# Rescheduling of the row-maximum transposes (nm0, nm1) in the attention step table

A Trainium2 kernel in raw Bass, reviewed for correctness before it was run.

## The reference

~~~python
import numpy as np
import jax
import jax.numpy as jnp
def _softmax(x, axis=-1):
    return jax.nn.softmax(x, axis=axis)
def _gelu(x):
    return jax.nn.gelu(x, approximate=True)
def _silu(x):
    return jax.nn.silu(x)
def _sigmoid(x):
    return jax.nn.sigmoid(x)
def _layernorm(x, axis=-1, eps=1e-05):
    m = jnp.mean(x, axis=axis, keepdims=True)
    v = jnp.var(x, axis=axis, keepdims=True)
    return (x - m) / jnp.sqrt(v + eps)
def _scatter_add(tgt, idx, src, axis=0):
    return tgt.at[idx].add(src)
def _segment_sum(src, seg, n):
    return jax.ops.segment_sum(src, seg, n)
kernel_name = 'mk_early_fusion_d1_tok_img1024_r4_10bf60'
def setup_inputs(seed: int=0):
    np.random.seed(seed)
    _w = jnp.asarray
    def _rec_inputs():
        import jax
        import jax.numpy as jnp
        _rk = jax.random.key(seed)
        x = -0.00150118 + 0.499729 * jax.random.normal(jax.random.fold_in(_rk, 1), (32, 256, 64, 2), jnp.float32)
        txt = 0.00326275 + 2.8086 * jax.random.normal(jax.random.fold_in(_rk, 2), (32, 77, 256), jnp.float32)
        return (x, txt)
    x, txt = _rec_inputs()
    def _L0_tok_setup():
        import jax, jax.numpy as jnp
        import numpy as np
        import math
        H = 256
        N = 64
        CH = 1
        SEQ_L = 256
        key = jax.random.key(seed)
        k1, k2, k3, k4 = jax.random.split(key, 4)
        log_dt = jax.random.uniform(k1, (H,), dtype=jnp.float32, minval=math.log(0.001), maxval=math.log(0.1))
        inv_A_real = jnp.log(0.5 * jnp.ones((H, N), jnp.float32)) + 0.1 * jax.random.normal(k2, (H, N), dtype=jnp.float32)
        A_imag = jnp.broadcast_to(math.pi * jnp.arange(N, dtype=jnp.float32), (H, N)).copy()
        B_ri = jax.random.normal(k3, (H, N, 2), dtype=jnp.float32) * 0.5
        C_ri = jax.random.normal(k4, (CH, H, N, 2), dtype=jnp.float32) * 0.5
        return {'log_dt': log_dt, 'inv_A_real': inv_A_real, 'A_imag': A_imag, 'B_ri': B_ri, 'C_ri': C_ri, 'L': SEQ_L}
    _L0_tok_all = _L0_tok_setup()
    _L0_tok_in = {k: v for k, v in _L0_tok_all.items() if k in ('log_dt', 'inv_A_real', 'A_imag', 'B_ri')}
    del _L0_tok_all
    def _L0_attn_setup():
        import jax, jax.numpy as jnp
        import numpy as np
        N_HEAD = 16
        MASK_PENALTY = 10000.0
        def _split_heads(t, n_head):
            B, S, D = t.shape
            return t.reshape(B, S, n_head, D // n_head).transpose(0, 2, 1, 3)
        key = jax.random.key(seed)
        k1, k2, k3 = jax.random.split(key, 3)
        B, S, D = (2, 512, 256)
        x = jax.random.normal(k1, (B, S, D), dtype=jnp.float32)
        w_attn = jax.random.normal(k2, (D, 3 * D), dtype=jnp.float32) * 0.02
        b_attn = jnp.zeros((3 * D,), dtype=jnp.float32)
        w_proj = jax.random.normal(k3, (D, D), dtype=jnp.float32) * 0.02
        b_proj = jnp.zeros((D,), dtype=jnp.float32)
        return {'x': x, 'w_attn': w_attn, 'b_attn': b_attn, 'w_proj': w_proj, 'b_proj': b_proj}
    _L0_attn_all = _L0_attn_setup()
    _L0_attn_in = {k: v for k, v in _L0_attn_all.items() if k in ('w_attn', 'b_attn', 'w_proj', 'b_proj')}
    del _L0_attn_all
    def _L0_ffn_setup():
        import jax, jax.numpy as jnp
        import numpy as np
        B, S, D, H, E = (64, 256, 256, 64, 8)
        EPS = 1e-05
        key = jax.random.key(seed)
        ks = jax.random.split(key, 8)
        x = jax.random.normal(ks[0], (B, S, D), jnp.float32)
        return {'x': x, 'ln_g': jnp.ones((D,), jnp.float32), 'ln_b': jnp.zeros((D,), jnp.float32), 'bn_g': jnp.ones((D,), jnp.float32), 'bn_b': jnp.zeros((D,), jnp.float32), 'bn_mean': jax.random.normal(ks[1], (D,), jnp.float32) * 0.01, 'bn_var': jnp.ones((D,), jnp.float32), 'Wr': jax.random.normal(ks[2], (D, E), jnp.float32) * 0.02, 'br': jnp.zeros((E,), jnp.float32), 'W_down': jax.random.normal(ks[3], (E, D, H), jnp.float32) * 0.02, 'b_down': jnp.zeros((E, H), jnp.float32), 'W_up': jax.random.normal(ks[4], (E, H, D), jnp.float32) * 0.02, 'b_up': jnp.zeros((E, D), jnp.float32)}
    _L0_ffn_all = _L0_ffn_setup()
    _L0_ffn_in = {k: v for k, v in _L0_ffn_all.items() if k in ('ln_g', 'ln_b', 'bn_g', 'bn_b', 'bn_mean', 'bn_var', 'Wr', 'br', 'W_down', 'b_down', 'W_up', 'b_up')}
    del _L0_ffn_all
    return {'x': x, 'txt': txt, 'L0_tok_log_dt': _L0_tok_in['log_dt'], 'L0_tok_inv_A_real': _L0_tok_in['inv_A_real'], 'L0_tok_A_imag': _L0_tok_in['A_imag'], 'L0_tok_B_ri': _L0_tok_in['B_ri'], 'L0_attn_w_attn': _L0_attn_in['w_attn'], 'L0_attn_b_attn': _L0_attn_in['b_attn'], 'L0_attn_w_proj': _L0_attn_in['w_proj'], 'L0_attn_b_proj': _L0_attn_in['b_proj'], 'L0_ffn_ln_g': _L0_ffn_in['ln_g'], 'L0_ffn_ln_b': _L0_ffn_in['ln_b'], 'L0_ffn_bn_g': _L0_ffn_in['bn_g'], 'L0_ffn_bn_b': _L0_ffn_in['bn_b'], 'L0_ffn_bn_mean': _L0_ffn_in['bn_mean'], 'L0_ffn_bn_var': _L0_ffn_in['bn_var'], 'L0_ffn_Wr': _L0_ffn_in['Wr'], 'L0_ffn_br': _L0_ffn_in['br'], 'L0_ffn_W_down': _L0_ffn_in['W_down'], 'L0_ffn_b_down': _L0_ffn_in['b_down'], 'L0_ffn_W_up': _L0_ffn_in['W_up'], 'L0_ffn_b_up': _L0_ffn_in['b_up']}
def reference(x, txt, L0_tok_log_dt, L0_tok_inv_A_real, L0_tok_A_imag, L0_tok_B_ri, L0_attn_w_attn, L0_attn_b_attn, L0_attn_w_proj, L0_attn_b_proj, L0_ffn_ln_g, L0_ffn_ln_b, L0_ffn_bn_g, L0_ffn_bn_b, L0_ffn_bn_mean, L0_ffn_bn_var, L0_ffn_Wr, L0_ffn_br, L0_ffn_W_down, L0_ffn_b_down, L0_ffn_W_up, L0_ffn_b_up):
    import jax
    import jax.numpy as jnp
    def _L0_tok_ref(log_dt, inv_A_real, A_imag, B_ri, C_ri, L):
        import jax, jax.numpy as jnp
        import numpy as np
        import math
        H = 256
        N = 64
        CH = 1
        SEQ_L = 256
        dt = jnp.exp(log_dt)
        A = -jnp.exp(inv_A_real) + 1j * A_imag
        B = B_ri[..., 0] + 1j * B_ri[..., 1]
        C = C_ri[..., 0] + 1j * C_ri[..., 1]
        dtA = A * dt[:, None]
        dA = (1.0 + dtA / 2) / (1.0 - dtA / 2)
        C_term = C * B[None]
        log_dA = jnp.log(dA)
        V = jnp.exp(log_dA[:, :, None] * jnp.arange(L))
        K = 2.0 * jnp.einsum('chn,hnl->chl', C_term, V).real
        return K.astype(jnp.float32)
    def _L0_attn_ref(x, w_attn, b_attn, w_proj, b_proj):
        import jax, jax.numpy as jnp
        import numpy as np
        N_HEAD = 16
        MASK_PENALTY = 10000.0
        def _split_heads(t, n_head):
            B, S, D = t.shape
            return t.reshape(B, S, n_head, D // n_head).transpose(0, 2, 1, 3)
        B, S, D = x.shape
        qkv = x @ w_attn + b_attn
        q, k, v = jnp.split(qkv, 3, axis=2)
        q = _split_heads(q, N_HEAD)
        k = _split_heads(k, N_HEAD)
        v = _split_heads(v, N_HEAD)
        dh = D // N_HEAD
        w = jnp.einsum('bhqd,bhkd->bhqk', q, k) / jnp.sqrt(jnp.asarray(dh, dtype=q.dtype))
        i = jnp.arange(S)[:, None]
        j = jnp.arange(S)[None, :]
        b = (i >= j).astype(w.dtype)
        w = w * b - MASK_PENALTY * (1.0 - b)
        w = jax.nn.softmax(w, axis=-1)
        a = jnp.einsum('bhqk,bhkd->bhqd', w, v)
        a = a.transpose(0, 2, 1, 3).reshape(B, S, D)
        return a @ w_proj + b_proj
    def _L0_ffn_ref(x, ln_g, ln_b, bn_g, bn_b, bn_mean, bn_var, Wr, br, W_down, b_down, W_up, b_up):
        import jax, jax.numpy as jnp
        import numpy as np
        B, S, D, H, E = (64, 256, 256, 64, 8)
        EPS = 1e-05
        mu = jnp.mean(x, axis=-1, keepdims=True)
        var = jnp.var(x, axis=-1, keepdims=True)
        z = (x - mu) * jax.lax.rsqrt(var + EPS) * ln_g + ln_b
        z_sent = jnp.mean(z, axis=1)
        z_bn = (z_sent - bn_mean) * jax.lax.rsqrt(bn_var + EPS) * bn_g + bn_b
        probs = jax.nn.softmax(z_bn @ Wr + br, axis=-1)
        idx = jnp.argmax(probs, axis=-1)
        gate = jnp.take_along_axis(probs, idx[:, None], axis=1)[:, 0]
        h = jax.nn.relu(jnp.einsum('bsd,bdh->bsh', z, W_down[idx]) + b_down[idx][:, None, :])
        y = jnp.einsum('bsh,bhd->bsd', h, W_up[idx]) + b_up[idx][:, None, :]
        return y * gate[:, None, None]
    h = _L0_tok_ref(L0_tok_log_dt, L0_tok_inv_A_real, L0_tok_A_imag, L0_tok_B_ri, x, 256)
    h = jnp.concatenate([h, txt], axis=1)
    h = h + _L0_attn_ref(_layernorm(h, axis=-1), L0_attn_w_attn, L0_attn_b_attn, L0_attn_w_proj, L0_attn_b_proj)
    h = h + _L0_ffn_ref(_layernorm(h, axis=-1), L0_ffn_ln_g, L0_ffn_ln_b, L0_ffn_bn_g, L0_ffn_bn_b, L0_ffn_bn_mean, L0_ffn_bn_var, L0_ffn_Wr, L0_ffn_br, L0_ffn_W_down, L0_ffn_b_down, L0_ffn_W_up, L0_ffn_b_up)
    return h
_drawn_inputs = setup_inputs
def setup_inputs(seed=0):
    import zlib
    import numpy as np
    out = dict(_drawn_inputs(seed))
    spreads = {'L0_attn_b_attn': (0.0, 0.8),
     'L0_attn_b_proj': (0.0, 0.299),
     'L0_ffn_ln_g': (1.0, 0.6),
     'L0_ffn_ln_b': (0.0, 0.8),
     'L0_ffn_bn_g': (1.0, 0.6),
     'L0_ffn_bn_b': (0.0, 0.8),
     'L0_ffn_bn_var': (1.0, 0.6),
     'L0_ffn_br': (0.0, 0.8),
     'L0_ffn_b_down': (0.0, 0.8),
     'L0_ffn_b_up': (0.0, 0.8)}
    factors = {'L0_attn_w_attn': 8.0,
     'L0_attn_w_proj': 6.175,
     'L0_ffn_bn_mean': 8.0,
     'L0_ffn_Wr': 8.0,
     'L0_ffn_W_down': 8.0,
     'L0_ffn_W_up': 8.0}
    for name, (base, spread) in spreads.items():
        noise = np.random.default_rng([zlib.crc32(name.encode()), seed]).standard_normal(out[name].shape)
        drawn = base * np.exp(spread * noise) if base else spread * noise
        out[name] = jnp.asarray(drawn.astype(out[name].dtype))
    for name, factor in factors.items():
        out[name] = (out[name] * factor).astype(out[name].dtype)
    return out
~~~

## The kernel before

This version passed the check below.

Parts that the change does not touch are left out, as marked.

~~~python
import concourse.bass as bass
from concourse import mybir
from collections import namedtuple
from contextlib import ExitStack
F32 = mybir.dt.float32
F16 = mybir.dt.float16
BF16 = mybir.dt.bfloat16
U32 = mybir.dt.uint32
ALU = mybir.AluOpType
ACT = mybir.ActivationFunctionType
AX = mybir.AxisListType
P = 128
BATCH, HK, NS, D = 32, 256, 64, 256
TXT = 77
SEQ = HK + TXT
SEQP = 3 * P
HEADS, DH = 16, 16
EXPERTS, HID = 8, 64
EPS = 1e-5
CD = D // P
HR = 2 * DH
R3 = 3 * HR
MASKED = -30000.0
EULER = 2.718281828459045
HP = HK // 2
HPC = 16
CHUNKS = HP // HPC
LV = 128
SQUARINGS = 7
QT = [(0, TXT), (TXT, TXT + P), (TXT + P, SEQ)]
KT = [(0, 0), (P, P), (2 * P, 2 * P)]
W0, W1, W2 = SEQ, SEQ - P, SEQ - 2 * P
def build_tokens(nc, x, log_dt, inv_a, a_imag, b_ri, scratch):
# ... lines 34 to 36 left out
    with ctx:
        def sb(name, shape, dt=F32):
            return ctx.enter_context(nc.sbuf_tensor(name, shape, dt))
        def sem(name):
            return ctx.enter_context(nc.semaphore(name))
# ... lines 42 to 66 left out
        tp = ctx.enter_context(nc.psum_tensor("tp", [P, 2, 512], F32))
        kp = [[ctx.enter_context(nc.psum_tensor(f"kp{q}{s}", [P, 4, LV], F32)) for s in range(2)] for q in range(2)]
# ... lines 69 to 91 left out
        LINKS = 1 + 4 * SQUARINGS
# ... lines 93 to 143 left out
                def body(k, m, q):
                    if isinstance(k, int) and k == 0:
                        pool.wait_ge(z_ready, 1)
                    pool.wait_ge(a0_ready, 2 * k + 2)
                    hs = bass.ds(HPC * k, HPC)
                    def zb(z):
                        return z[:, SQUARINGS, hs].unsqueeze(2).broadcast_to([P, HPC, BATCH])
                    src = a[q][:, :, :, 0, :]
                    dst = a[q][:, :, :, 1, :]
                    pool.tensor_tensor(dst[:, 0], src[:, 0], zb(zr), ALU.mult).then_inc(a1_mul, 1)
                    pool.tensor_tensor(dst[:, 1], src[:, 1], zb(zr), ALU.mult).then_inc(a1_mul, 1)
                    if not (isinstance(k, int) and k == 0):
                        pool.wait_ge(a1_ready, k)
                    pool.tensor_tensor(atmp[:, 0], src[:, 1], zb(zi), ALU.mult).then_inc(a1_mul, 1)
                    pool.tensor_tensor(atmp[:, 1], src[:, 0], zb(nzi), ALU.mult).then_inc(a1_mul, 1)
                    pool.wait_ge(a1_mul, 4 * k + 4)
                    pool.tensor_tensor(dst, dst, atmp[:], ALU.add).then_inc(a1_ready, 1)
                chunks(pool, body)
            @block.scalar
            def _(act):
                act.wait_ge(z_link, 2)
                act.copy(bt[:, :, :], tp[:, 0, 256:512].rearrange("p (r h) -> p r h", r=2)).then_inc(bt_ready, 1)
                def take_c(k, q):
                    act.wait_ge(ct_ready, k + 1)
                    if not first(k):
                        act.wait_ge(k_ready, 4 * k - 4)
                    for ri in range(2):
                        act.mul(a[q][:, ri, :, 0, :].rearrange("p h c -> p c h"),
                                tp[:, ri, :].rearrange("p (c h) -> p c h", h=HPC),
                                1.0 - 2.0 * ri).then_inc(a0_ready, 1)
                take_c(0, 0)
                def body(k, m, q):
                    if not last(k):
                        take_c(k + 1, 1 - q)
                    if not first(k):
                        act.wait_ge(hst_out[q], 64 * m)
                    for g in range(4):
                        act.wait_ge(k_ready, 4 * k + g + 1)
                        for par in range(2):
                            rows = slice(64 * par, 64 * par + 64)
                            act.copy(hst[q][rows, 4 * g:4 * g + 4, :], kp[par][g % 2][rows, :, :]).then_inc(k_taken, 1)
                chunks(act, body)
            @block.vector
            def _(dve):
                n = [0]
                def step(ins):
                    n[0] += 1
                    ins.then_inc(link, 1)
                def done():
                    dve.wait_ge(link, n[0])
                dve.wait_ge(pow_done, 2)
                dve.wait_ge(par_in, 64)
                dtb = dt[:].unsqueeze(2).broadcast_to([P, 2, NS])
                step(dve.scalar_tensor_tensor(wr[:], decay[:], -0.5, dtb, ALU.mult, ALU.mult))
                step(dve.scalar_tensor_tensor(wi[:], ai[:], 0.5, dtb, ALU.mult, ALU.mult))
                done()
                step(dve.tensor_scalar(sq[:], wr[:], -1.0, 1.0, ALU.mult, ALU.add))
                step(dve.tensor_tensor(tot[:].rearrange("p (q n) -> p q n", q=2), wi[:], wi[:], ALU.mult))
                done()
                wi2 = tot[:].rearrange("p (q n) -> p q n", q=2)
                step(dve.tensor_tensor(den[:], sq[:], sq[:], ALU.mult))
                step(dve.scalar_tensor_tensor(pre[:, 0], wr[:], 1.0, sq[:], ALU.add, ALU.mult))
                done()
                step(dve.tensor_tensor(den[:], den[:], wi2, ALU.add))
                step(dve.tensor_tensor(pre[:, 0], pre[:, 0], wi2, ALU.subtract))
                done()
                step(dve.reciprocal(den[:], den[:]))
                done()
                dve.tensor_tensor(pre[:, 0], pre[:, 0], den[:], ALU.mult).then_inc(pre_ready, 1)
                dve.scalar_tensor_tensor(pre[:, 1], wi[:], 2.0, den[:], ALU.mult, ALU.mult).then_inc(pre_ready, 1)
                dve.tensor_scalar(pre[:, 2], braw[:, :, :, 0], 2.0, None, ALU.mult).then_inc(pre_ready, 1)
                dve.tensor_scalar(pre[:, 3], braw[:, :, :, 1], 2.0, None, ALU.mult).then_inc(pre_ready, 1)
                dve.wait_ge(pre_t, 1)
                c = 0
                def zstep(ins):
                    ins.then_inc(z_link, 1)
                zstep(dve.tensor_copy(zr[:, 0, :], tp[:, 0, 0:P]))
                zstep(dve.tensor_copy(zi[:, 0, :], tp[:, 0, P:2 * P]))
                c += 2
                for k in range(SQUARINGS):
                    dve.wait_ge(z_link, c)
                    zstep(dve.tensor_tensor(dif[:], zr[:, k], zi[:, k], ALU.subtract))
                    zstep(dve.tensor_tensor(tot[:], zr[:, k], zi[:, k], ALU.add))
                    zstep(dve.scalar_tensor_tensor(zi[:, k + 1], zr[:, k], 2.0, zi[:, k], ALU.mult, ALU.mult))
                    c += 3
                    dve.wait_ge(z_link, c)
                    zstep(dve.tensor_tensor(zr[:, k + 1], dif[:], tot[:], ALU.mult))
                    c += 1
                dve.wait_ge(z_link, c)
                zstep(dve.tensor_scalar(nzi[:], zi[:], -1.0, None, ALU.mult))
                c += 1
                dve.wait_ge(z_link, c)
                dve.tensor_copy(dif[:, 0:1], dt[:, 0:1]).then_inc(z_ready, 1)
                def body(k, m, q):
                    hs = bass.ds(HPC * k, HPC)
                    base = LINKS * k
                    if isinstance(k, int) and k == 0:
                        dve.wait_ge(bt_ready, 1)
                    if not first(k):
                        dve.wait_ge(k_ready, 4 * k - 4)
                    dve.tensor_copy(v[q][:, :, :, 0:1], bt[:, :, hs].unsqueeze(3)).then_inc(v_link, 1)
                    c = 1
                    for s in range(SQUARINGS):
                        w = 1 << s
                        def zb(z):
                            return z[:, s, hs].unsqueeze(2).broadcast_to([P, HPC, w])
                        lo = v[q][:, :, :, 0:w]
                        hi = v[q][:, :, :, w:2 * w]
                        tmp = vtmp[:, :, :, 0:w]
                        dve.wait_ge(v_link, base + c)
                        dve.tensor_tensor(tmp[:, 0], lo[:, 1], zb(nzi), ALU.mult).then_inc(v_link, 1)
                        dve.tensor_tensor(tmp[:, 1], lo[:, 0], zb(zi), ALU.mult).then_inc(v_link, 1)
                        dve.tensor_tensor(hi, lo, z_both(s, hs, w), ALU.mult).then_inc(v_link, 1)
                        c += 3
                        dve.wait_ge(v_link, base + c)
                        ins = dve.tensor_tensor(hi, hi, tmp, ALU.add)
                        c += 1
                        if s == SQUARINGS - 1:
                            ins.then_inc(v_ready, 1)
                            dve.sem_inc(v_link, 1)
                        else:
                            ins.then_inc(v_link, 1)
                def z_both(s, hs, w):
                    return zr[:, s, hs].unsqueeze(1).unsqueeze(3).broadcast_to([P, 2, HPC, w])
                chunks(dve, body)
            @block.tensor
            def _(pe):
                pe.wait_ge(ident_set, 2)
                pe.wait_ge(pre_ready, 4)
                for j in range(4):
                    ins = pe.transpose(tp[:, 0, P * j:P * j + P], pre[:, j].rearrange("p q n -> p (q n)"), ident[:])
                ins.then_inc(pre_t, 1)
                pe.wait_ge(bt_ready, 1)
                pe.wait_ge(z_link, 2)
                def turn_c(k, m, q):
                    pe.wait_ge(xin_in[q], 64 * m + 64)
                    if not (isinstance(k, int) and k == 0):
                        pe.wait_ge(a0_ready, 2 * k)
                    for ri in range(2):
                        for t in range(4):
                            src = xin[q][:, t, :].rearrange("p (f r) -> p r f", r=2)[:, ri, :]
                            ins = pe.transpose(tp[:, ri, P * t:P * t + P], src, ident[:])
                    ins.then_inc(ct_ready, 1)
                turn_c(0, 0, 0)
                def body(k, m, q):
                    if not last(k):
                        turn_c(k + 1, m if q == 0 else m + 1, 1 - q)
                    pe.wait_ge(v_ready, k + 1)
                    pe.wait_ge(a1_ready, k + 1)
                    for g in range(4):
                        if not (isinstance(k, int) and k == 0 and g < 2):
                            pe.wait_ge(k_taken, 8 * k + 2 * g - 2)
                        pe.sem_inc(pe_passed, 1)
                        for h in range(4 * g, 4 * g + 4):
                            for par in range(2):
                                rows = slice(64 * par, 64 * par + 64)
                                for ri in range(2):
                                    ins = pe.matmul(kp[par][g % 2][rows, h % 4, :],
                                                    a[q][rows, ri, h, :, :].rearrange("p i c -> p (i c)"),
                                                    v[q][rows, ri, h, :], start=ri == 0, stop=ri == 1)
                        ins.then_inc(k_ready, 1)
                chunks(pe, body)
STEPS = [
    ["st0", "st1", "sc", ("pv3", -1, 0)],
    ["st0", ("ot0", -1, 1), "st1", ("ot1", -1, 0), "sc", ("ot2", -1, 1), ("v01", 1, 0)],
    ["st0", ("ox0", -1, 1), "st1", ("ox1", -1, 0), "sc", ("fd", -2, 1), ("pv0", 0, 0)],
    ["st0", ("nm1", 0, 1), "st1", ("v2", 1, 0), ("pr01", -1, 1), "sc", ("pr2", -1, 0)],
    ["st0", ("xt0", 2, 1), "st1", ("xt1", 2, 0), "sc", ("fu01", -2, 1), ("pv1", 0, 0)],
    ["st0", ("q0", 2, 1), "st1", ("k0", 2, 0), "sc", ("k1", 2, 1)],
    ["st0", ("zt0", -1, 0), "st1", ("zt1", -1, 1), "sc", ("fu2", -2, 0), ("pv2", 0, 1)],
    ["st0", ("nm0", 1, 0), "st1", ("q1", 2, 1), "sc", ("rt", -1, 0)],
]
SLICES = [x for step in STEPS for x in step if not isinstance(x, str)]
Q_DMAS = 13 * 16
K_DMAS = 12 * 16
ACT_TAKES = ("xt0", "xt1", "q0", "q1", "k0", "k1", "nm0", "nm1", "ox0", "ox1", "zt0", "zt1", "rt", "fd",
             "pv0", "pv1", "pv2", "pv3")
JOBS = 8
PSLOTS = 4
Batch = namedtuple("Batch", "at half par")
def batch(m, e):
    return Batch(2 * m + e, m + e // 2, e % 2)
def live(b):
    return not isinstance(b.at, int) or 0 <= b.at < BATCH
def iterations(eng, body):
    for i in range(-2, 3):
        body(0, i)
    with eng.Fori(1, BATCH // 2 - 2) as m:
        body(m, 1)
        body(m, 2)
    for i in range(BATCH - 3, BATCH + 2):
        body(0, i)
def need(eng, sem, count):
    if not isinstance(count, int) or count > 0:
        eng.wait_ge(sem, count)
def score_job(m, e, j):
    return (batch(m, e + 1), j - 3) if j >= 3 else (batch(m, e), j + 5)
def slice_before(m, e, name):
    k = [x[0] for x in SLICES].index(name)
    bank = SLICES[k][2]
    while True:
        k -= 1
        if k < 0:
            k += len(SLICES)
            e -= 1
        if e < -2 and isinstance(m, int):
            return None
        other, d, its = SLICES[k]
        if its == bank and live(batch(m, e + d)):
            return other, batch(m, e + d)
def build_layer(nc, scratch, txt, w_attn, b_attn, w_proj, b_proj, ln_g, ln_b, bn_g, bn_b, bn_mean, bn_var,
                w_r, b_r, w_down, b_down, w_up, b_up, out):
    ctx = ExitStack()
    with ctx:
        def sb(name, shape, dt=F32):
            return ctx.enter_context(nc.sbuf_tensor(name, shape, dt))
        def sem(name):
            return ctx.enter_context(nc.semaphore(name))
        ident = sb("ident", [P, P])
        ident16 = sb("ident16", [P, P], BF16)
        later = sb("later", [P, P], BF16)
        minus_half = sb("minus_half", [P, 4])
        band = sb("band", [P, 8])
        band2 = sb("band2", [P, 2])
        wa = sb("wa", [P, CD, 3 * D])
        wp = sb("wp", [P, CD, D])
        wrt = sb("wrt", [P, CD, EXPERTS])
        bqk = sb("bqk", [P, 4])
        wah = sb("wah", [P, CD, 3 * D], F16)
        wal = sb("wal", [P, CD, 3 * D], F16)
        bv = sb("bv", [P, HEADS, DH])
        bp = sb("bp", [P, D])
        brt = sb("brt", [P, EXPERTS])
        lng = sb("lng", [P, CD])
        lnb = sb("lnb", [P, CD])
        bng = sb("bng", [P, CD])
        bnb = sb("bnb", [P, CD])
        bnm = sb("bnm", [P, CD])
        bnv = sb("bnv", [P, CD])
        bns = sb("bns", [P, CD])
        bnt = sb("bnt", [P, CD])
        h = sb("h", [P, 3, D])
        stats = sb("stats", [P, 3, 6])
        mv = sb("mv", [P, 3, 2])
        var1 = sb("var1", [P, 3])
        rstd1 = sb("rstd1", [P, 3])
        xn = sb("xn", [P, 3, D])
        xh = sb("xh", [P, CD, SEQ], F16)
        xl = sb("xl", [P, CD, SEQ], F16)
        qh = sb("qh", [P, CD, SEQ], F16)
        ql = sb("ql", [P, CD, SEQ], F16)
        kh = sb("kh", [P, CD, SEQ], F16)
        kl = sb("kl", [P, CD, SEQ], F16)
        qm = [sb(f"qm{q}", [P, JOBS, SEQ], F16) for q in range(2)]
        kp = [sb(f"kp{q}", [R3, JOBS, SEQ], F16) for q in range(2)]
        km = [sb(f"km{q}", [P, HEADS, SEQP], F16) for q in range(2)]
        zero = sb("zero", [2, JOBS // 2, SEQ], F16)
        v = [sb(f"v{q}", [P, 3, HEADS, 2 * DH]) for q in range(2)]
        mx = [sb(f"mx{u}", [P, 3, P]) for u in range(2)]
        pr = [sb(f"pr{s}", [P, 3, W0 + W2]) for s in range(PSLOTS)]
        ot = [sb(f"ot{q}", [P, 4, SEQ]) for q in range(2)]
        rden = sb("rden", [P, 3, HEADS])
        on = sb("on", [P, 3, D])
        ont = sb("ont", [P, CD, SEQ])
        res = sb("res", [P, 3, D])
        h2 = [sb(f"h2{q}", [P, 3, D]) for q in range(2)]
        stats2 = sb("stats2", [P, 3, 6])
        mv2 = sb("mv2", [P, 3, 2])
        var2 = sb("var2", [P, 3])
        rstd2 = sb("rstd2", [P, 3])
        zn = sb("zn", [P, 3, D])
        zt = sb("zt", [P, CD, SEQ])
        zsum = sb("zsum", [P, CD])
        zb = sb("zb", [P, CD])
        logit = sb("logit", [P, EXPERTS])
        top = sb("top", [P, 8])
        topi = sb("topi", [P, 8], U32)
        shifted = sb("shifted", [P, EXPERTS])
        expd = sb("expd", [P, EXPERTS])
        esum = sb("esum", [P, 1])
        gate = sb("gate", [P, 1])
        wd = sb("wd", [P, CD, HID])
        wu = sb("wu", [HID + 1, D])
        bd = sb("bd", [HID, 1])
        hid = sb("hid", [HID + 1, SEQ])
        ob = sb("ob", [P, 3, D])
        st = ctx.enter_context(nc.psum_tensor("st", [P, 3, 512], F32))
        sc = ctx.enter_context(nc.psum_tensor("sc", [P, 3, 512], F32))
        banks = [ctx.enter_context(nc.psum_tensor(f"shared{q}", [P, 512], F32)) for q in range(2)]
        bank_of = {n: banks[q] for n, _, q in SLICES}
        weights_in = sem("weights_in")
        pool_set = sem("pool_set")
        dve_set = sem("dve_set")
        setup_done = sem("setup_done")
        made = {n: sem(f"made_{n}") for n, _, _ in SLICES}
        taken = {n: sem(f"taken_{n}") for n, _, _ in SLICES}
        h_in = sem("h_in")
        stats_ready = sem("stats_ready")
        mv_ready = sem("mv_ready")
        var_ready = sem("var_ready")
        rstd_ready = sem("rstd_ready")
        xn_ready = sem("xn_ready")
        xh_ready = sem("xh_ready")
        qh_ready = sem("qh_ready")
        kh_ready = sem("kh_ready")
        nm_part = sem("nm_part")
        q_placed = [sem(f"q_placed{c}") for c in range(CD)]
        k_placed = sem("k_placed")
        km_ready = sem("km_ready")
        sc_ready = sem("sc_ready")
        mx_ready = sem("mx_ready")
        st_ready = sem("st_ready")
        exp_done = sem("exp_done")
        causal = sem("causal")
        rden_ready = sem("rden_ready")
        res_in = sem("res_in")
        res_ready = sem("res_ready")
        stats2_ready = sem("stats2_ready")
        mv2_ready = sem("mv2_ready")
        var2_ready = sem("var2_ready")
        rstd2_ready = sem("rstd2_ready")
        zn_ready = sem("zn_ready")
        zb_mul = sem("zb_mul")
        zb_ready = sem("zb_ready")
        top_ready = sem("top_ready")
        topi_ready = sem("topi_ready")
        shifted_ready = sem("shifted_ready")
        esum_ready = sem("esum_ready")
        gate_ready = sem("gate_ready")
        expert_in = sem("expert_in")
        stored = sem("stored")
        passed = {n: sem(f"passed_{n}") for n in ("sp", "pool", "dve", "pe")}
        NEED_POOL = 15
        with nc.Block() as block:
            @block.sync
            def _(sp):
# ... lines 480 to 506 left out
                def body(m, e):
                    b = batch(m, e)
                    if live(b):
                        need(sp, taken["pr2"], b.at)
                        sp.sem_inc(passed["sp"], 1)
                        load(res, b, res_in)
# ... lines 513 to 524 left out
                    if live(b):
                        sp.wait_ge(taken["fu2"], b.at + 1)
                        sp.sem_inc(passed["sp"], 1)
                        o = out[bass.ds(b.at, 1), :, :]
# ... lines 529 to 609 left out
            def _(act):
                act.wait_ge(dve_set, 1)
                act.wait_ge(pool_set, NEED_POOL)
                def take(name, b):
                    db = bank_of[name]
                    act.wait_ge(made[name], b.at + 1)
                    if name in ("xt0", "xt1"):
                        act.copy(xh[:, int(name[2]), :], db[:, 0:SEQ]).then_inc(xh_ready, 1)
                    elif name in ("q0", "q1"):
                        c = int(name[1])
                        need(act, q_placed[c], Q_DMAS * b.at)
                        act.activation(qh[:, c, :], db[:, 0:SEQ], ACT.Identity, bias=bqk[:, c:c + 1]).then_inc(qh_ready, 1)
                    elif name in ("k0", "k1"):
                        c = int(name[1])
                        need(act, k_placed, K_DMAS * b.at)
                        act.activation(kh[:, c, :], db[:, 0:SEQ], ACT.Identity, bias=bqk[:, 2 + c:3 + c]).then_inc(kh_ready, 1)
                    elif name in ("nm0", "nm1"):
                        for i in range(4):
                            done = taken[name] if i == 3 else nm_part
                            act.mul(qm[b.par][R3:P, 4 * int(name[2]) + i, :], db[HR * i:HR * i + HR, 0:SEQ], -1.0).then_inc(done, 1)
                    elif name in ("ox0", "ox1"):
                        act.copy(ont[:, int(name[2]), :], db[:, 0:SEQ]).then_inc(taken[name], 1)
                    elif name in ("zt0", "zt1"):
                        c = int(name[2])
                        act.activation(zt[:, c, :], db[:, 0:SEQ], ACT.Identity, bias=lnb[:, c:c + 1], scale=lng[:, c:c + 1],
                                       accum_out=zsum[:, c:c + 1]).then_inc(taken[name], 1)
                    elif name == "rt":
                        act.wait_ge(shifted_ready, b.at + 1)
                        act.activation(expd[:], shifted[:], ACT.Exp, accum_out=esum[:]).then_inc(esum_ready, 1)
                    elif name == "fd":
                        act.activation(hid[0:HID, :], db[0:HID, 0:SEQ], ACT.Relu, bias=bd[:]).then_inc(taken[name], 1)
                    elif name[0:2] == "pv":
# ... lines 642 to 648 left out
                def body(m, e):
                    for j in range(JOBS):
                        order = [x for x in STEPS[j] if x[0:1] != ("nm0",) and x[0:1] != ("nm1",)]
                        order[order.index("st1") + 1:order.index("st1") + 1] = [x for x in STEPS[j] if x not in order]
                        for item in order:
                            if item == "st1" and live(batch(m, e)):
                                exps(batch(m, e), j)
                            elif not isinstance(item, str) and live(batch(m, e + item[1])):
# ... lines 657 to 660 left out
            def _(dve):
# ... lines 662 to 708 left out
                def take(name, b):
                    db = bank_of[name]
                    if name in ("xt0", "xt1"):
                        c = int(name[2])
                        dve.wait_ge(xh_ready, 2 * b.at + c + 1)
                        dve.tensor_tensor(xl[:, c, :], db[:, 0:SEQ], xh[:, c, :], ALU.subtract).then_inc(taken[name], 1)
                    elif name in ("q0", "q1"):
                        c = int(name[1])
                        dve.wait_ge(qh_ready, 2 * b.at + c + 1)
# ... lines 718 to 724 left out
                    elif name == "v01":
                        dve.wait_ge(made[name], b.at + 1)
                        dve.tensor_tensor(v[b.par][:, 0:2, :, 0:DH], db[:].rearrange("p (t h d) -> p t h d", t=2, d=DH),
                                          bv[:].unsqueeze(1).broadcast_to([P, 2, HEADS, DH]), ALU.add).then_inc(taken[name], 1)
                    elif name == "v2":
                        dve.wait_ge(made[name], b.at + 1)
                        dve.tensor_tensor(v[b.par][0:TXT, 2, :, 0:DH], db[0:TXT, 0:D].rearrange("p (h d) -> p h d", d=DH),
                                          bv[0:TXT], ALU.add).then_inc(taken[name], 1)
                    elif name in ("ot0", "ot1", "ot2"):
# ... lines 734 to 739 left out
                        dve.tensor_tensor(on[0:n, t, :].rearrange("p (h d) -> p h d", d=DH), o[:, :, 0:DH],
                                          rden[0:n, t, :].unsqueeze(2).broadcast_to([n, HEADS, DH]), ALU.mult).then_inc(taken[name], 1)
                    elif name == "pr01":
                        dve.wait_ge(res_ready, b.at + 1)
                        dve.wait_ge(made[name], b.at + 1)
                        dve.tensor_tensor(h2[b.par][:, 0:2, :], db[:].rearrange("p (t n) -> p t n", t=2), res[:, 0:2, :],
                                          ALU.add).then_inc(taken[name], 1)
                    elif name == "pr2":
                        dve.wait_ge(made[name], b.at + 1)
                        dve.tensor_tensor(h2[b.par][0:TXT, 2, :], db[0:TXT, 0:D], res[0:TXT, 2, :], ALU.add).then_inc(taken[name], 1)
                        dve.wait_ge(taken["pr01"], b.at + 1)
                        dve.wait_ge(taken["pr2"], b.at + 1)
                        statistics(h2[b.par], stats2, mv2, b, stats2_ready, mv2_ready)
                    elif name == "rt":
                        dve.wait_ge(made[name], b.at + 1)
                        dve.tensor_tensor(logit[:], db[:, 0:EXPERTS], brt[:], ALU.add).then_inc(taken[name], 1)
# ... lines 756 to 762 left out
                    elif name == "fu01":
                        dve.wait_ge(made[name], b.at + 1)
                        need(dve, stored, 32 * b.at)
                        dve.scalar_tensor_tensor(ob[:, 0:2, :], db[:].rearrange("p (t n) -> p t n", t=2), gate[:], h2[b.par][:, 0:2, :],
                                                 ALU.mult, ALU.add).then_inc(taken[name], 1)
                    elif name == "fu2":
                        dve.wait_ge(made[name], b.at + 1)
                        dve.scalar_tensor_tensor(ob[0:TXT, 2, :], db[0:TXT, 0:D], gate[0:TXT], h2[b.par][0:TXT, 2, :],
# ... lines 771 to 777 left out
                def maxima(m, e, j):
# ... lines 779 to 783 left out
                    dve.wait_ge(sc_ready, JOBS * b.at + jb + 1)
                    dve.reduce_max(rows[:, 2, c:c + 2], sc[:, 0:2, 0:W0], AX.X).then_inc(mx_ready, 1)
                    dve.reduce_max(rows[0:TXT, 0, c:c + 2], sc[0:TXT, 0:2, W0:W0 + W2], AX.X).then_inc(mx_ready, 1)
                    dve.reduce_max(rows[:, 1, c:c + 2], sc[:, 2, 0:2 * W1].rearrange("p (a c) -> p a c", a=2),
                                   AX.X).then_inc(mx_ready, 1)
                def body(m, e):
                    for j in range(JOBS):
                        for item in STEPS[j]:
                            if item == "sc":
                                b, pair = (batch(m, e + 1), j - 2) if j >= 2 else (batch(m, e), j + 6)
                                if live(b):
# ... lines 795 to 814 left out
                        if j == 6 and live(b):
                            dve.wait_ge(taken["zt1"], b.at + 1)
                            dve.tensor_tensor(zb[:], zsum[:], bns[:], ALU.mult).then_inc(zb_mul, 1)
                            dve.wait_ge(zb_mul, b.at + 1)
# ... lines 819 to 821 left out
            def _(pe):
# ... lines 823 to 826 left out
                def make(name, b, before):
# ... lines 828 to 830 left out
                    if name in ("xt0", "xt1"):
                        c = int(name[2])
                        pe.wait_ge(xn_ready, 3 * b.at + 3)
                        for t in range(3):
                            ins = pe.transpose(db[:, P * t:P * t + P], xn[:, t, P * c:P * c + P], ident[:])
                    elif name in ("q0", "q1", "k0", "k1"):
                        col = (D if name[0] == "k" else 0) + P * int(name[1])
                        pe.wait_ge(taken["xt1"], b.at + 1)
                        for c in range(CD):
                            for n, (w, x) in enumerate(((wah, xh), (wah, xl), (wal, xh))):
                                ins = pe.matmul(db[:, 0:SEQ], w[:, c, col:col + P], x[:, c, :],
                                                start=c + n == 0, stop=c * n == 2)
                    elif name in ("v01", "v2"):
                        for n, t in enumerate((0, 1) if name == "v01" else (2,)):
                            k = tile(t)
                            for c in range(CD):
                                for i, (x, w) in enumerate(((xh, wah), (xh, wal), (xl, wah))):
                                    ins = pe.matmul(db[0:k.stop - k.start, D * n:D * n + D], x[:, c, k], w[:, c, 2 * D:3 * D],
                                                    start=c + i == 0, stop=c * i == 2)
                    elif name in ("nm0", "nm1"):
                        u = int(name[2])
                        pe.wait_ge(mx_ready, 3 * (JOBS * b.at + 4 * u + 4))
                        for t, (q0, q1) in enumerate(QT):
                            n = q1 - q0
                            ins = pe.transpose(db[:, q0:q1], mx[u][0:n, t, :], ident[0:n, 0:n])
                    elif name in ("ot0", "ot1", "ot2"):
                        k = tile(int(name[2]))
                        pe.wait_ge(taken["pv3"], b.at + 1)
                        for g in range(4):
                            ins = pe.transpose(db[0:k.stop - k.start, P * g:P * g + P], ot[b.par][:, g, k], ident[:])
                    elif name in ("ox0", "ox1"):
                        c = int(name[2])
                        for t in range(3):
                            k = tile(t)
                            n = k.stop - k.start
                            ins = pe.transpose(db[:, k], on[0:n, t, P * c:P * c + P], ident[0:n, 0:n])
                    elif name in ("pr01", "pr2"):
                        pe.wait_ge(taken["ox1"], b.at + 1)
                        for n, t in enumerate((0, 1) if name == "pr01" else (2,)):
                            k = tile(t)
                            for c in range(CD):
                                ins = pe.matmul(db[0:k.stop - k.start, D * n:D * n + D], ont[:, c, k], wp[:, c, :],
                                                start=c == 0, stop=c == CD - 1)
                    elif name in ("zt0", "zt1"):
                        c = int(name[2])
                        pe.wait_ge(zn_ready, 3 * b.at + 3)
                        for t in range(3):
                            k = tile(t)
                            n = k.stop - k.start
                            ins = pe.transpose(db[:, k], zn[0:n, t, P * c:P * c + P], ident[0:n, 0:n])
                    elif name == "rt":
                        pe.wait_ge(zb_ready, b.at + 1)
                        for c in range(CD):
                            ins = pe.matmul(db[:, 0:EXPERTS], zb[:, c:c + 1].broadcast_to([P, P]), wrt[:, c, :],
                                            start=c == 0, stop=c == CD - 1)
                    elif name == "fd":
                        pe.wait_ge(expert_in, 64 * b.at + 64)
                        pe.wait_ge(taken["zt1"], b.at + 1)
                        for c in range(CD):
                            ins = pe.matmul(db[0:HID, 0:SEQ], wd[:, c, :], zt[:, c, :], start=c == 0, stop=c == CD - 1)
                    elif name in ("fu01", "fu2"):
                        pe.wait_ge(taken["fd"], b.at + 1)
                        for n, t in enumerate((0, 1) if name == "fu01" else (2,)):
                            k = tile(t)
                            ins = pe.matmul(db[0:k.stop - k.start, D * n:D * n + D], hid[:, k], wu[:], start=True, stop=True)
                    elif name[0:2] == "pv":
                        g = int(name[2])
                        if g == 0:
                            pe.wait_ge(taken["v2"], b.at + 1)
                        pe.wait_ge(causal, 3 * (JOBS * b.at + 2 * g + 2))
                        pe.sem_inc(passed["pe"], 1)
# ... lines 902 to 919 left out
                def scores(b, j):
# ... lines 921 to 924 left out
                    for a in range(2):
                        hd = 2 * j + a
                        for (q0, q1), o in zip(QT, (sc[0:TXT, a, W0:W0 + W2], sc[:, 2, W1 * a:W1 * a + W1], sc[:, a, 0:W0])):
                            n = q1 - q0
                            pe.matmul(o[:, q0:q1], ident16[:, 0:n], later[:, 0:n], start=True, stop=False, skip_group_check=True)
                            ins = pe.matmul(o, qm[b.par][:, j, q0:q1], km[b.par][:, hd, 0:q1],
                                            start=False, stop=True, skip_group_check=True)
                    ins.then_inc(sc_ready, 1)
                def body(m, e):
                    now = batch(m, e)
                    for j in range(JOBS):
                        for item in STEPS[j]:
                            if item == "sc":
                                b, jb = score_job(m, e, j)
                                if live(b):
# ... lines 940 to 946 left out
_INS = ['x', 'txt', 'L0_tok_log_dt', 'L0_tok_inv_A_real', 'L0_tok_A_imag', 'L0_tok_B_ri', 'L0_attn_w_attn',
# ... lines 948 to 950 left out
def kernel(**inputs):
# ... lines 952 to 957 left out
    for name in _INS:
        a = _np.ascontiguousarray(inputs[name])
        arrays[f"in_{name}_dram"] = a
        args.append(nc.dram_tensor(f"in_{name}_dram", a.shape, _mybir.dt.from_np(a.dtype), kind="ExternalInput").ap())
    out = nc.dram_tensor("out_0_dram", (32, 333, 256), _mybir.dt.float32, kind="ExternalOutput").ap()
    scratch = nc.dram_tensor("token_scratch", (32, 256, 256), _mybir.dt.float32, kind="Internal").ap()
# ... lines 964 to 969 left out
~~~

## The change

The layer is software-pipelined over eight steps per batch, and `STEPS` lists which shared-bank slices run in each step. The change makes the negated row-maximum transposes as soon as their score jobs are issued: `nm1` moves to the end of step 2 and `nm0` to the end of step 6. The gaps left in steps 3 and 7 are closed by moving `v2`, `pr01` and `q1` up. Bank numbers and batch offsets stay the same, and the bank hand-over waits follow from the table through `slice_before`.

~~~diff
--- before.py
+++ after.py
@@ -305,14 +305,14 @@
                 chunks(pe, body)
 STEPS = [
     ["st0", "st1", "sc", ("pv3", -1, 0)],
     ["st0", ("ot0", -1, 1), "st1", ("ot1", -1, 0), "sc", ("ot2", -1, 1), ("v01", 1, 0)],
-    ["st0", ("ox0", -1, 1), "st1", ("ox1", -1, 0), "sc", ("fd", -2, 1), ("pv0", 0, 0)],
-    ["st0", ("nm1", 0, 1), "st1", ("v2", 1, 0), ("pr01", -1, 1), "sc", ("pr2", -1, 0)],
+    ["st0", ("ox0", -1, 1), "st1", ("ox1", -1, 0), "sc", ("fd", -2, 1), ("pv0", 0, 0), ("nm1", 0, 1)],
+    ["st0", ("v2", 1, 0), "st1", ("pr01", -1, 1), "sc", ("pr2", -1, 0)],
     ["st0", ("xt0", 2, 1), "st1", ("xt1", 2, 0), "sc", ("fu01", -2, 1), ("pv1", 0, 0)],
     ["st0", ("q0", 2, 1), "st1", ("k0", 2, 0), "sc", ("k1", 2, 1)],
-    ["st0", ("zt0", -1, 0), "st1", ("zt1", -1, 1), "sc", ("fu2", -2, 0), ("pv2", 0, 1)],
-    ["st0", ("nm0", 1, 0), "st1", ("q1", 2, 1), "sc", ("rt", -1, 0)],
+    ["st0", ("zt0", -1, 0), "st1", ("zt1", -1, 1), "sc", ("fu2", -2, 0), ("pv2", 0, 1), ("nm0", 1, 0)],
+    ["st0", ("q1", 2, 1), "st1", "sc", ("rt", -1, 0)],
 ]
 SLICES = [x for step in STEPS for x in step if not isinstance(x, str)]
 Q_DMAS = 13 * 16
 K_DMAS = 12 * 16
~~~

## The check

The check is the build for the chip, then a run in the instruction-level simulator with its race detector on. The run must end, and the outputs must be finite and agree with the reference within bounds. The ways it can end:

A. it passes
B. a data race: two accesses to the same memory (SBUF, PSUM or DRAM) that nothing orders, a PSUM bank conflict among them
C. a semaphore race: a wait that different increments can meet, or an increment or clear that is not ordered with a wait and can change what the wait sees
D. deadlock or hang: instructions wait on each other for ever, whether the build finds the cycle, the simulator stops, or the run times out
E. NaN or inf turns up in an output or on the way
F. wrong values: finite, but they differ from the reference by more than the check allows
G. a read of memory that was never written or still holds another tile's data, or an access out of bounds
H. the build refuses the kernel: no space, an operand or instruction that the hardware rules do not allow, or a check of the builder such as low-precision accumulation
I. the chip stops the program with an error

## The review, before the run

**Data dependence of the moved slices.** `score_job` gives step 2 job 7 of the current batch and step 6 job 3 of the next batch. `nm1` waits for `mx_ready` at 3·(8b+8), and `nm0` waits for 3·(8b+4). Both now follow the `sc` that supplies their last maxima, so on PE and DVE alone the move is legal.

**Bank order on PE.** `slice_before` recomputes predecessors from the table. `nm1` (bank 1) now follows `fd`, and `nm0` (bank 0) follows `fu2`. `pv0` (bank 0) still follows `ox1`, and `pv2` (bank 1) still follows `zt1`. These waits keep PE from overwriting a bank still being read, so no PSUM conflict is visible.

**Order on ACT, the place of least trust.** ACT does not walk the table as written. It removes `nm0` and `nm1` and puts them back directly behind `st1`, with `order[order.index("st1") + 1:order.index("st1") + 1] = [x for x in STEPS[j] if x not in order]`. Formerly step 3 gave ACT `st0, st1, nm1, v2, …`, with no ACT slice of that step between `st1` and `nm1`. PE had also issued `nm1` before `st1`. Now step 2 reads:

- PE: st0, ox0, st1, ox1, sc, fd, pv0, nm1
- ACT: st0, ox0, st1, **nm1**, ox1, sc, fd, pv0

ACT must therefore take `nm1` before `ox1` and `fd`, while PE makes it after both and after `pv0`.

**Trip by trip.**

- e=0, step 2: `ox1` (batch −1) and `fd` (batch −2) are not live. The bank-0 predecessor of `pv0` is `v01`, which DVE takes. PE reaches `nm1(0)` and ACT takes it, so this trip passes.
- e=1, step 2: `ox1` is batch 0 and live. ACT finishes `exps(…, 2)` and then stops in `act.wait_ge(made[name], b.at + 1)`, that is `made["nm1"]` ≥ 2. Only one increment exists, from batch 0.
- PE issues `ox1(0)` and job 7, skips `fd(-1)`, and comes to `pv0(1)`. `slice_before(0, 1, "pv0")` steps over `fd` (bank 1) and returns `("ox1", batch 0)`. PE waits for `taken["ox1"]` ≥ 1.
- That increment comes only from ACT's `act.copy(ont[...]...).then_inc(taken[name], 1)` for `ox1`, which stands behind `nm1` in ACT's stream.

ACT waits for PE's `nm1`, PE waits for ACT's `ox1`, and neither can advance. ACT's queue is strict FIFO (the Trainium skill, PSUM page), so nothing overtakes. DVE, Pool and SP then run dry behind them.

From e=2 there would be a second cycle, because `nm1` itself needs `taken["fd"]`, which ACT also reaches later. Step 6 has the same shape: ACT takes `nm0` before `zt1`, while PE's `pv2` in bank 1 needs `taken["zt1"]`. The step-2 cycle at e=1 is reached first.

The wait at the head of `make` is in omitted lines, but its `before` argument and `slice_before` leave little else it could be. Without it, `pv0` would overwrite bank 0 unordered with ACT's read of `ox1`.

**Checked and found safe before that point.**

- `nm0(0)` at e=−1 and `nm0(1)` at e=0 write different `qm` halves, each for the first time. In step 6 of those trips `zt1` is not live, so ACT passes.
- `pv0` needs `causal` for jobs 0 and 1, whose exponentials ACT issued in steps 0 and 1.
- `v2`, `pr01` and `q1` keep their relative order within their banks and on their takers.
- Per-batch increment counts of `made`, `taken`, `nm_part` and `mx_ready` are unchanged.
- Shapes, dtypes, allocations and numerics are untouched, and the token stage is unaffected.

Chances: A 3%, B 2%, C 1%, D 92%, E 0.5%, F 0.5%, G 0.5%, H 0.3%, I 0.2%.

Forecast: D.

## The result

The version deadlocked.

~~~text
DeadlockException: Deadlock detected!
simulate(): machine quiescent with 12 timeline(s) still parked — deadlock:
  core 0 I-1776: parked on SemWait { wait: SyncWait { sync_type: semaphore, id: 168, ant_name: Some("taken_pr2"), wait_mode: sem_ge_imm, wait_value: Some(1), wait_reg: None }, receive_overhead_ns: 0 }
  core 0 I-2494: parked on SemWait { wait: SyncWait { sync_type: semaphore, id: 200, ant_name: Some("exp_done"), wait_mode: sem_ge_imm, wait_value: Some(24), wait_reg: None }, receive_overhead_ns: 8 }
  core 0 I-3104: parked on SemWait { wait: SyncWait { sync_type: semaphore, id: 138, ant_name: Some("made_nm1"), wait_mode: sem_ge_imm, wait_value: Some(2), wait_reg: None }, receive_overhead_ns: 8 }
  core 0 I-3105: parked on DeviceAcquire { device: Engine { engine: Activation, component: WAIT_STAGE }, role: OTHER, parts: DeviceParts { mask: 65535, mode: 0 } }
  core 0 I-3106: parked on DeviceAcquire { device: Engine { engine: Activation, component: WAIT_STAGE }, role: OTHER, parts: DeviceParts { mask: 65535, mode: 0 } }
  core 0 I-3107: parked on DeviceAcquire { device: Engine { engine: Activation, component: WAIT_STAGE }, role: OTHER, parts: DeviceParts { mask: 65535, mode: 0 } }
  core 0 I-3109: parked on DeviceAcquire { device: Engine { engine: Activation, component: WAIT_STAGE }, role: OTHER, parts: DeviceParts { mask: 65535, mode: 0 } }
  core 0 I-3111: parked on DeviceAcquire { device: Engine { engine: Activation, component: WAIT_STAGE }, role: OTHER, parts: DeviceParts { mask: 65535, mode: 0 } }
  core 0 I-3113: parked on DeviceAcquire { device: Engine { engine: Activation, component: WAIT_STAGE }, role: OTHER, parts: DeviceParts { mask: 65535, mode: 0 } }
  core 0 I-3936: parked on SemWait { wait: SyncWait { sync_type: semaphore, id: 139, ant_name: Some("made_v2"), wait_mode: sem_ge_imm, wait_value: Some(3), wait_reg: None }, receive_overhead_ns: 7 }
  core 0 I-3938: parked on DeviceAcquire { device: Engine { engine: DVE, component: WAIT_STAGE }, role: OTHER, parts: DeviceParts { mask: 65535, mode: 0 } }
  core 0 I-5494: parked on SemWait { wait: SyncWait { sync_type: semaphore, id: 162, ant_name: Some("taken_ox1"), wait_mode: sem_ge_imm, wait_value: Some(1), wait_reg: None }, receive_overhead_ns: 12 }
  Core 0: PE waits for ACT, ACT waits for PE.
  The program has branches, so an instruction said to be still to come may never run.
[cut]
~~~

## The repair

A later version passed the same check. Against the failing version:

~~~diff
--- before.py
+++ after.py
@@ -642,21 +642,19 @@
                         act.copy(ot[b.par][:, int(name[2]), :], db[:, 0:SEQ]).then_inc(taken[name], 1)
                 def exps(b, j):
                     p = pr[j % PSLOTS]
                     act.wait_ge(st_ready, JOBS * b.at + j + 1)
                     need(act, made[f"pv{(j - 4) % JOBS // 2}"], b.at + (1 if j >= 4 else 0))
                     act.activation(p[:, 0:2, :], st[:, 0:2, 0:W0 + W2], ACT.Exp).then_inc(exp_done, 1)
                     act.activation(p[:, 2, :], st[:, 2, 0:2 * W1], ACT.Exp).then_inc(exp_done, 1)
                 def body(m, e):
                     for j in range(JOBS):
-                        order = [x for x in STEPS[j] if x[0:1] != ("nm0",) and x[0:1] != ("nm1",)]
-                        order[order.index("st1") + 1:order.index("st1") + 1] = [x for x in STEPS[j] if x not in order]
-                        for item in order:
+                        for item in STEPS[j]:
                             if item == "st1" and live(batch(m, e)):
                                 exps(batch(m, e), j)
                             elif not isinstance(item, str) and live(batch(m, e + item[1])):
                                 if item[0] in ACT_TAKES:
                                     take(item[0], batch(m, e + item[1]))
                 iterations(act, body)
             @block.vector
             def _(dve):
                 for q in range(2):
~~~

## Why

**The lines at fault.** The table change moved `("nm1", 0, 1)` to the end of step 2 and `("nm0", 1, 0)` to the end of step 6. PE makes the slices in that order. ACT does not take them in that order, because it still applied

`order[order.index("st1") + 1:order.index("st1") + 1] = [x for x in STEPS[j] if x not in order]`

This pulls `nm0` and `nm1` to the place directly behind `st1`. In the old table that was harmless. The slice stood just before `st1` in step 3 or step 7, so ACT moved it past its own exponentials and past no other slice. In the new table the same line moves `nm1` ahead of `ox1`, `fd` and `pv0`.

**Order of events.** Take the unrolled trip m=0, e=1, step 2, where `ox1` belongs to batch 0, and `pv0` and `nm1` belong to batch 1.

- ACT code order: `exps` for batch 1 job 2, then `nm1(1)`, `ox1(0)`, `pv0(1)`.
- PE code order: `ox1(0)`, score job 7, `pv0(1)`, `nm1(1)`. `fd(-1)` is not live.

PE makes `ox1(0)` in bank 0. The next slice in bank 0 is `pv0(1)`, for which `slice_before` returns `ox1` of batch 0, so PE waits for `taken["ox1"]` ≥ 1. That increment comes from ACT's take of `ox1(0)`, which stands behind `nm1(1)` in ACT's stream. ACT stands at `act.wait_ge(made[name], b.at + 1)` for `nm1`, with b.at = 1. It needs 2, and the second increment comes from PE's `nm1(1)`, which stands behind `pv0(1)`.

The log shows both ends: `made_nm1` with value 2 and `taken_ox1` with value 1, then "PE waits for ACT, ACT waits for PE." A wait for `taken["ox1"]` ≥ 1 also belongs to `pr01(0)` and `pr2(0)`. Those come in step 3, after PE's `nm1(1)`. Had PE got that far, ACT would not be parked.

The other waiters fit the same spot:

- `exp_done` ≥ 24 is twelve `exps` calls of two increments each. The twelfth is batch 1 job 3, and ACT has got only as far as job 2.
- `made_v2` ≥ 3 is `v2` of batch 2, in step 3 of the same trip.
- `taken_pr2` ≥ 1 is the load of `res` for batch 1. It needs `pr2(0)`, also in step 3.

**The repair.** It deletes the two lines that build `order` and loops with `for item in STEPS[j]:`. ACT now takes `ox1(0)` before `nm1(1)`. PE has already made `ox1(0)`, so ACT can raise `taken["ox1"]`, PE can make `pv0(1)` and then `nm1(1)`, and ACT finds it later.

Step 6 is put right by the same edit, since `zt1` and `pv2` now come before `nm0` on ACT as on PE.

This is a cure. No wait, increment or bank is altered; only ACT's order changes, to match the producer's. Every line of the hunk belongs to it. The new table stayed as it was, so the positions of `nm0`, `nm1`, `v2`, `pr01` and `q1` are not wrong in themselves. Putting the old table back also avoids the fault, since that version passed.

**Not settled.** The statement in `make` that waits on `before` is in lines left out; the parked `taken_ox1` wait confirms its effect. Two further cycles follow from the code but were never reached (not run). One is in step 6 of the same trip, through `pv2` and `zt1`. The other is in step 2 from e=2, where `nm1` itself needs `taken["fd"]`.

## On a chip

It would hang on a chip too: the two waits are ordinary semaphore waits in the program, and neither engine can reach the increment the other needs. This rests on the code and on the Trainium skill's page "Debugging Trainium Hangs", which names an unsatisfiable set of semaphore waits as a cause of hangs. No run on a chip is shown.

## The review in hindsight

The review was right in letter, engine pair, trip and both semaphore values. The deciding step was to doubt that ACT walks the table as written: "ACT does not walk the table as written." It then wrote out the PE and ACT lists for step 2 side by side, which showed `nm1` last on one engine and directly behind `st1` on the other.

The second useful step was to test trips in order. At e=0 neither `ox1` nor `fd` is live, so the inversion is harmless there. At e=1 `ox1(0)` is live, and `slice_before(0, 1, "pv0")` yields the wait that the log shows parked.

The review also marked an inference about lines it could not read, the wait at the head of `make`, and the log bears it out. The further cycles at e=2 and in step 6 were argued from the code and have not been run. No real flaw shows.

## What to carry to other kernels

When a schedule table drives several engines, look for any engine that reorders, filters or shifts its entries before use, and write out each engine's list again after every edit to the table. Where a producer waits for a shared bank to be taken, the consumer must not wait for a later slice before it has released an earlier one that the producer still needs released before it can make that later slice. Check the trips in turn until every slice between the two places is live, because the pipeline's first trips can hide the inversion, and one live slice between the places can be enough: here `fd` was not yet live.
